# A change to a kernel

A Trainium2 kernel in raw Bass for eight cores. Each change is traced through the code before it is run; then its result is given, and at the end why.

## The inputs

From the reference program:

~~~python
kernel_name = 'mk_adj_resnorm_d1_adj_256_2a7fae'
_drawn_inputs = setup_inputs
def setup_inputs(seed: int = 0):
    np.random.seed(seed)
    _w = jnp.asarray
    def _rec_inputs():
        import jax
        import jax.numpy as jnp
        _gk = jax.random.key(seed)
        x = -0.0005207 + 1.001 * jax.random.normal(jax.random.fold_in(_gk, 1), (8, 2048, 256), jnp.float32)
        _w = (1.0 + jnp.arange(2048, dtype=jnp.float32)) ** -0.5
        _w = _w / _w.mean()
        _pij = jnp.clip(0.0078125 * _w[:, None] * _w[None, :], 0.0, 1.0)
        _a = jax.random.uniform(jax.random.fold_in(_gk, 2), (8, 2048, 2048)) < _pij
        adj = _a.astype(jnp.int32)
        return x, adj
    x, adj = _rec_inputs()
    def _L0_gnn_setup():
        import jax, jax.numpy as jnp
        import numpy as np
        B, N, D = (8, 1024, 256)
        H, HO = (4, 64)
        T = 5
        NEG = -1000000000.0
        EPS = 1e-06
        key = jax.random.key(seed)
        ks = jax.random.split(key, 6)
        nodes_embed = jax.random.normal(ks[0], (B, N, D), dtype=jnp.float32)
        node_adj = jax.random.randint(ks[1], (B, N, N), 0, T + 1)
        W = jax.random.normal(ks[2], (H, D, HO), dtype=jnp.float32) * (1.0 / np.sqrt(D))
        a_src = jax.random.normal(ks[3], (H, T, HO), dtype=jnp.float32) * 0.1
        a_dst = jax.random.normal(ks[4], (H, T, HO), dtype=jnp.float32) * 0.1
        bias = jnp.zeros((H, HO), dtype=jnp.float32)
        ln_gamma = jnp.ones((H, HO), dtype=jnp.float32)
        ln_beta = jnp.zeros((H, HO), dtype=jnp.float32)
        return {'nodes_embed': nodes_embed, 'node_adj': node_adj, 'W': W, 'a_src': a_src, 'a_dst': a_dst, 'bias': bias, 'ln_gamma': ln_gamma, 'ln_beta': ln_beta}
    _L0_gnn_all = _L0_gnn_setup()
    _L0_gnn_in = {k: v for k, v in _L0_gnn_all.items() if k in ('W', 'a_src', 'a_dst', 'bias', 'ln_gamma', 'ln_beta', )}
    del _L0_gnn_all
    return {
        "x": x,
        "adj": adj,
        "L0_gnn_W": _L0_gnn_in["W"],
        "L0_gnn_a_src": _L0_gnn_in["a_src"],
        "L0_gnn_a_dst": _L0_gnn_in["a_dst"],
        "L0_gnn_bias": _L0_gnn_in["bias"],
        "L0_gnn_ln_gamma": _L0_gnn_in["ln_gamma"],
        "L0_gnn_ln_beta": _L0_gnn_in["ln_beta"],
    }
def setup_inputs(seed=0):
    import zlib
    import numpy as np
    out = dict(_drawn_inputs(seed))
    spreads = {'L0_gnn_bias': (0.0, 0.1), 'L0_gnn_ln_gamma': (1.0, 0.2), 'L0_gnn_ln_beta': (0.0, 0.1)}
    factors = {}
    for name, (base, spread) in spreads.items():
        noise = np.random.default_rng([zlib.crc32(name.encode()), seed]).standard_normal(out[name].shape)
        drawn = base * np.exp(spread * noise) if base else spread * noise
        out[name] = jnp.asarray(drawn.astype(out[name].dtype))
    for name, factor in factors.items():
        out[name] = (out[name] * factor).astype(out[name].dtype)
    return out
~~~

## The kernel

This version passes the check below. Parts that the changes do not touch are left out, as marked.

~~~python
import numpy as np
from contextlib import ExitStack
import concourse.bass as bass
from concourse import mybir
F32 = mybir.dt.float32
F16 = mybir.dt.float16
BF16 = mybir.dt.bfloat16
F8 = mybir.dt.float8e4
U32 = mybir.dt.uint32
I32 = mybir.dt.int32
ALU = mybir.AluOpType
ACT = mybir.ActivationFunctionType
AX = mybir.AxisListType
CORES = 8
P = 128
EDGE4 = 0x38383838
NOT_EDGE4 = 0xC7C7C7C7
BIG = 2.0 ** 100
# ... lines 19 to 25 left out
SPAN_LIMIT = 11.0
LOW_LIMIT = 60.0
SIZE_LIMIT = 1e6
# ... lines 29 to 40 stand in the diff
    def rebase(self, base):
        self.base, self.n = base, 0
    def chain(self, eng, ins):
        ins.then_inc(self.sem, 1)
        self.n += 1
        eng.wait_ge(self.sem, self.base + self.n)
def wait(eng, sem, value):
# ... lines 48 to 57 stand in the diff
    TILES = N // P
    Q = TILES // 4
    HALF = N // HALVES
    HT = HALF // P
    UNITS = HALVES * H
    E1 = HO + 1
    SC = 2 * H
    WE = D + SC
    assert (N, D, H, HO) == (2048, 256, 4, 64) and TILES * SC == P
    TAIL = [(0, 4), (4, 4)]
    ctx = ExitStack()
    with ctx:
        def sb(name, shape, dt=F32):
            return ctx.enter_context(nc.sbuf_tensor(name, shape, dt))
        def sem(name):
            return ctx.enter_context(nc.semaphore(name))
        Mt = sb("Mt", [P, HALVES, Q, HALF, 4], F8)
        Gm = sb("Gm", [P, MASK_SLOTS, HALF, 4], F8)
# ... lines 76 to 81 stand in the diff
        xr = xT[:].rearrange("p q k i -> p (q k i)").rearrange("p (t d) -> p t d", d=D)
        low = sb("low", [P, HT, E1])
# ... lines 84 to 89 stand in the diff
        rowsS = sb("rowsS", [P, P])
        dd = sb("dd", [P, H, TILES])
        sm = sb("sm", [P, H, TILES])
        hf = sb("hf", [P, H, E1])
        hpart = sb("hpart", [P, H, E1], BF16)
        hs = sb("hs", [P, H, E1], BF16)
        gammaB = sb("gammaB", [P, D])
        betaB = sb("betaB", [P, D])
        biasB = sb("biasB", [P, D])
# ... lines 99 to 103 left out
        pm = sb("pm", [P, 2 * SC])
        mx = sb("mx", [2 * SC, 1])
        mmb = sb("mmb", [P, 2 * SC])
        rd = sb("rd", [P, HT])
        st = sb("st", [P, HT * 2, 6])
        lnT = sb("lnT", [P, 3, HT * 2])
# ... lines 110 to 116 stand in the diff
        rs2 = sb("rs2", [P, HT])
        rst = sb("rst", [P, HT])
        rsh = sb("rsh", [P, HT])
# ... lines 120 to 123 left out
        xpart = sb("xpart", [P, KB, Q])
# ... lines 125 to 129 left out
        acc = ctx.enter_context(nc.psum_tensor("acc", [P, 8, 512], F32))
        tiles = acc[:].rearrange("p b (t e) -> p (b t) e", t=2)
        SPREAD, MISC = 4, 6
        rows_d = nc.dram_tensor("score_rows", [P, P], F32).ap()
        w_in = sem("w_in")
        we_in = sem("we_in")
        a_in = sem("a_in")
        const_in = sem("const_in")
        x_in = [sem(f"x_in{j}") for j in range(Q)]
        adj_in = [sem(f"adj_in{m}") for m in range(HALVES * Q)]
# ... lines 140 to 149 stand in the diff
        sB_set = sem("sB_set")
        s_full = sem("s_full")
        s_out = sem("s_out")
# ... lines 153 to 169 left out
        x_prep = sem("x_prep")
        u_done = sem("u_done")
        v_cmp = sem("v_cmp")
        gl_done = sem("gl_done")
# ... lines 174 to 178 left out
        res = sem("res")
        var2 = sem("var2")
# ... lines 181 to 183 left out
        vart = sem("vart")
# ... lines 185 to 193 left out
        def edge_words(m):
            return Mt[:, m // Q, m % Q].rearrange("p i c -> p (i c)").bitcast(U32)
        def mask_words(t, k):
            return t[:, k % MASK_SLOTS].rearrange("p i c -> p (i c)").bitcast(U32)
        def rows_of(t):
            return t[0].rearrange("(t p) d -> p t d", p=P)
        cmp_count = [sum(sum(c > 0 for c in DVE_SHARE[m]) for m in range(n)) for n in range(UNITS + 1)]
        ln_index = {(half, h0): half * 2 + i for half in range(HALVES) for i, (h0, _) in enumerate(LN_HEADS[half])}
# ... lines 202 to 207 stand in the diff
            for j in range(2, Q):
                sp.dma_start(xT[:, j], x_cols[j]).then_inc(x_in[j], 16)
            sp.wait_ge(rows_set, 1)
# ... lines 211 to 213 left out
            def load_scores(n):
                half, h = n // H, n % H
# ... lines 216 to 218 left out
                src = flat[h, 0:1, half * HALF:(half + 1) * HALF]
# ... lines 220 to 222 left out
            for dst, src in ((biasB, bias), (gammaB, gamma), (betaB, beta)):
                sp.dma_start(dst[:], src.rearrange("(o h) e -> o (h e)", o=1).to_broadcast([P, D])).then_inc(const_in, 16)
            sp.wait_ge(h_full, TILES)
            sp.wait_ge(sB_full, 4)
            sp.wait_ge(x_summed, Q)
            for half in range(HALVES):
                sp.dma_start(xr[:, half * HT:(half + 1) * HT, :], rows_of(x)[:, half * HT:(half + 1) * HT, :]
                             ).then_inc(xr_in[half], 16)
            for n in range(H, UNITS):
                load_scores(n)
            def store(ready, value, t0, nt):
                sp.wait_ge(ready, value)
                sp.dma_start(rows_of(out)[:, t0:t0 + nt, :], xr[:, t0:t0 + nt, :]).then_inc(y_out, 16)
            store(y_done, 1, 0, HT)
# ... lines 237 to 252 stand in the diff
            pool.wait_ge(made, 1)
            def load_edges(m):
                pool.dma_start(Mt[:, m // Q, m % Q], adj_cols[m]).then_inc(adj_in[m], 16)
# ... lines 256 to 263 stand in the diff
                return G.tensor_tensor(lo, t, hi, ALU.subtract)
            def residual_in(half):
                pool.wait_ge(xr_in[half], 16)
                for t in range(half * HT, (half + 1) * HT, 2):
                    v = xr[:, t:t + 2, :]
                    chain(G.tensor_tensor(v, v, betaB[:].unsqueeze(1).to_broadcast([P, 2, D]), ALU.add))
            def head_apply(half, h0):
                nh, index = dict(LN_HEADS[half])[h0], ln_index[half, h0]
# ... lines 272 to 274 left out
                for h in range(h0, h0 + nh):
                    each = lambda t: t[:, index, h - h0:k:nh].unsqueeze(2).to_broadcast(shape)
                    v = hx[:, half * HT:(half + 1) * HT, h, 0:HO]
                    y = xr[:, half * HT:(half + 1) * HT, h * HO:(h + 1) * HO]
                    chain(G.tensor_tensor(v, v, each(lnM), ALU.subtract))
                    chain(G.tensor_tensor(v, v, each(rs1), ALU.mult))
                    chain(G.tensor_tensor(v, v, gammaB[:, h * HO:(h + 1) * HO].unsqueeze(1).to_broadcast(shape), ALU.mult))
                    last = G.tensor_tensor(y, y, v, ALU.add)
                    if h < h0 + nh - 1:
                        chain(last)
                last.then_inc(res, 1)
# ... lines 286 to 289 left out
            for q in range(Q):
                pool.wait_ge(h_out, FEATURE_ORDER.index(4 * q + 3) + 1)
                chain(operands(0, 0, 4 * q, 4))
                operands(0, 1, 4 * q, 4).then_inc(x_prep0, 1)
                pool.wait_ge(x_prep0, q + 1)
            load_edges(7)
# ... lines 296 to 302 stand in the diff
            residual_in(1)
            head_apply(0, 0)
            head_apply(0, 2)
# ... lines 306 to 308 left out
        def _(act):
            act.dma_start(wc[:], w_cols).then_inc(w_in, 16)
            def sum_features(j):
                act.wait_ge(x_in[j], 16)
                junk = Gm[:, j].rearrange("p i c -> p (i c)").bitcast(F32).rearrange("p (k i) -> p k i", k=KB)
                for kb in range(KB):
                    last = nc.scalar.activation(junk[:, kb], xT[:, j, kb, :], ACT.Copy,
                                                accum_out=xpart[:, kb, j:j + 1])
                last.then_inc(x_summed, 1)
            def compare(n, q):
# ... lines 319 to 326 left out
                wait(act, gl_done, k - 3)
                for c in range(4 - DVE_SHARE[n][q]):
                    last = nc.scalar.activation(Us[q][:, :, c], sB[:, h, :], ACT.Relu,
                                                bias=dpos[:, h, 4 * q + c:4 * q + c + 1], scale=BIG, saturate=False)
                last.then_inc(u_done, 1)
            def deviation(src, dst, src_sem, dst_sem, value, eps):
                act.wait_ge(src_sem, value)
                nc.scalar.activation(dst, src, ACT.Sqrt, bias=eps[:, 0:1], scale=1.0).then_inc(dst_sem, 1)
            def head_deviation(half, h0):
                index, k = ln_index[half, h0], HT * dict(LN_HEADS[half])[h0]
                deviation(lnV[:, index, 0:k], rs1[:, index, 0:k], var1, std1, index + 1, epsH)
            def normalise(half, t0, nt, rs, value):
                act.wait_ge(nm_done, value)
                for t in range(t0, t0 + nt):
                    v = xr[:, half * HT + t, :]
                    last = nc.scalar.activation(v, v, ACT.Identity, bias=nmr[:, half, t:t + 1], scale=rs[:, t:t + 1])
# ... lines 343 to 345 left out
            for j in range(Q):
                sum_features(j)
            for n in range(UNITS):
                for q in range(Q):
# ... lines 350 to 352 left out
                        for dst, src, scale in ((Bx[:, 0], dd[:], 1.0), (Bx[:, 1], dd[:], SLOPE), (rowf[:], sm[:], SLOPE - 1.0)):
                            nc.scalar.activation(dst, src, ACT.Exp, scale=scale).then_inc(exp_done, 1)
                    if (n, q) == (4, 0):
# ... lines 356 to 364 stand in the diff
                deviation(mvh[:, t0:t0 + nt, 1], rsh[:, t0:t0 + nt], varh, stdh, g + 1, epsH)
                deviation(mvt[:, t0:t0 + nt, 1], rst[:, t0:t0 + nt], vart, stdt, g + 1, epsO)
                if g == 0:
# ... lines 368 to 378 stand in the diff
                    last = nc.tensor.matmul(acc[:, MISC, at:at + 4], wc[:, g, kb * P:(kb + 1) * P], ac[:, g, :],
                                            start=True, stop=True)
            last.then_inc(ws_full, 1)
            pe.wait_ge(ws_done, 1)
            def spread_scores(h, c):
                pe.wait_ge(x_in[c], 16)
                for kb in range(KB):
                    w = We[:, kb, D + 2 * h:D + 2 * h + 1].to_broadcast([P, P])
                    last = nc.tensor.matmul(acc[:, SPREAD + c, :], w, xT[:, c, kb, :], start=(kb == 0), stop=(kb == KB - 1))
                last.then_inc(sB_full, 1)
            def scores(q):
                pe.wait_ge(x_in[q], 16)
                for c in range(4):
                    for kb in range(KB):
                        last = nc.tensor.matmul(acc[:, MISC + q % 2, c * SC:(c + 1) * SC], xT[:, q, kb, c * P:(c + 1) * P],
                                                We[:, kb, D:WE], start=(kb == 0), stop=(kb == KB - 1))
                last.then_inc(s_full, 1)
            def project(i):
                t = FEATURE_ORDER[i]
                cols = WE if t >= HT else D
                wait(pe, h_out, i - 3)
                pe.wait_ge(x_in[t // 4], 16)
                for kb in range(KB):
                    last = nc.tensor.matmul(acc[:, i % 4, 0:cols], xT[:, t // 4, kb, t % 4 * P:(t % 4 + 1) * P],
                                            We[:, kb, 0:cols], start=(kb == 0), stop=(kb == KB - 1))
# ... lines 404 to 413 left out
            nc.tensor.transpose(acc[0:2 * SC, MISC, 0:P], pm[:], ident[:]).then_inc(pm_turned, 1)
            nc.tensor.transpose(acc[:, MISC + 1, 0:P], sd[:].rearrange("p h s t -> p (h s t)"), ident[:]).then_inc(sd_turned, 1)
# ... lines 416 to 428 left out
            for kb in range(KB):
                last = nc.tensor.matmul(acc[:, MISC + 1, 0:D], xtot[:, kb:kb + 1].to_broadcast([P, P]), We[:, kb, 0:D],
                                        start=(kb == 0), stop=(kb == KB - 1))
            last.then_inc(mean_full, 1)
            pe.wait_ge(h_out, TILES)
            def sums(n, q):
                h, k = n % H, 4 * n + q
                pe.wait_ge(gl_done, k + 1)
                if n == 0:
                    pe.wait_ge(x_prep0, q + 1)
                elif n < H and q % 2 == 0:
                    pe.wait_ge(x_prep, 2 * (n - 1) + q // 2 + 1)
# ... lines 441 to 446 left out
                for t in range(HT):
                    to = tiles[:, 8 * (n % 2) + t]
                    for c in range(4):
# ... lines 450 to 455 stand in the diff
                                         skip_group_check=True)
                        last = nc.tensor.matmul(to[:, E1:2 * E1], lower, v[:, 3 * E1:4 * E1], start=False,
                                                stop=(q == Q - 1 and c == 3), skip_group_check=True)
                    if q == Q - 1:
                        last = nc.tensor.matmul(to[:, 0:E1], ones[:], hs[:, h, :], start=False, stop=True, skip_group_check=True)
                    if t % 4 == 3:
                        last.then_inc(used, 1)
            for n in range(UNITS):
                for q in range(Q):
# ... lines 465 to 467 left out
            nc.tensor.matmul(acc[0:1, 0, 0:1], guard[:, 0:1], guard[:, 1:2], start=True, stop=True).then_inc(flag_sum, 1)
        @block.vector
        def _(dve):
# ... lines 471 to 473 left out
            def chain(ins):
                vs.chain(dve, ins)
            def take_scores(q):
                dve.wait_ge(s_full, q + 1)
                src = acc[:, MISC + q % 2, 0:4 * SC].rearrange("p (t h s) -> p h s t", t=4, h=H)
                V.tensor_scalar(sd[:, :, :, 4 * q:4 * q + 4], src, QUANTUM, QUANTUM, ALU.add, ALU.subtract).then_inc(s_out, 1)
                dve.wait_ge(s_out, q + 1)
                positions(q)
            def take_spread(h):
                for c in range(2):
                    dve.wait_ge(sB_full, 2 * h + c + 1)
                    V.tensor_scalar(sB[:, h, 512 * c:512 * (c + 1)], acc[:, SPREAD + c, :], QUANTUM, QUANTUM,
                                    ALU.add, ALU.subtract).then_inc(sB_set, 1)
            def positions(q):
                V.tensor_scalar(dpos[:, :, 4 * q:4 * q + 4], sd[:, :, 1, 4 * q:4 * q + 4], BIG, None, ALU.mult).then_inc(d_done, 1)
            def take_features(i):
                t = FEATURE_ORDER[i]
                dve.wait_ge(h_full, i + 1)
                last = V.tensor_copy(hx[:, t, :, 0:HO], acc[:, i % 4, 0:D].rearrange("p (h e) -> p h e", h=H))
                if t >= HT:
                    last = V.tensor_scalar(sd[:, :, :, t], acc[:, i % 4, D:WE].rearrange("p (h s) -> p h s", s=2), QUANTUM, QUANTUM,
                                           ALU.add, ALU.subtract)
                last.then_inc(h_out, 1)
            def compare(n, q):
                h = n % H
                if DVE_SHARE[n][q] == 0:
# ... lines 500 to 504 left out
                for c in range(4 - DVE_SHARE[n][q], 4):
# ... lines 506 to 509 left out
            def masks(n, q):
                m, k = n // H * Q + q, 4 * n + q
                if n % H == 0:
                    dve.wait_ge(adj_in[m], 16)
                wait(dve, v_cmp, compares[0])
# ... lines 515 to 521 stand in the diff
                chain(V.tensor_tensor(seen[:], edge_words(0) if m == 1 else seen[:], edge_words(m), ALU.bitwise_or))
            def evacuate(n, t0, nt):
                half, h = n // H, n % H
                a = tiles[:, 8 * (n % 2) + t0:8 * (n % 2) + t0 + nt]
                factors = rowf[:, h, half * HT + t0:half * HT + t0 + nt].unsqueeze(2).to_broadcast([P, nt, E1])
                w = low[:, t0:t0 + nt]
                dve.wait_ge(used, 8 * n + 6 + (t0 + nt) // 4)
                chain(V.tensor_tensor(w, a[:, :, E1:2 * E1], factors, ALU.mult))
                chain(V.tensor_tensor(a[:, :, 0:E1], a[:, :, 0:E1], w, ALU.add))
            def finish(n, t0, nt):
                half, h = n // H, n % H
                a = tiles[:, 8 * (n % 2) + t0:8 * (n % 2) + t0 + nt]
                v, r = a[:, :, 0:HO], rd[:, t0:t0 + nt]
                chain(V.reciprocal(r, a[:, :, HO]))
                chain(V.tensor_tensor(v, v, r.unsqueeze(2).to_broadcast([P, nt, HO]), ALU.mult))
                chain(V.tensor_tensor(v, v, biasB[:, h * HO:(h + 1) * HO].unsqueeze(1).to_broadcast([P, nt, HO]), ALU.add))
                dst = hx[:, half * HT + t0:half * HT + t0 + nt, h, 0:HO]
                last = V.scalar_tensor_tensor(dst, v, 0.0, dst, ALU.max, ALU.add)
# ... lines 540 to 549 left out
            def head_stats(half, h0):
                nh, index = dict(LN_HEADS[half])[h0], ln_index[half, h0]
                k = HT * nh
                for i in range(k):
                    last = V.bn_stats(st[:, i, :], hx[:, half * HT + i // nh, h0 + i % nh, 0:HO])
                chain(last)
                V.tensor_tensor(lnT[:, 0, 0:k], st[:, 0:k, 1], st[:, 0:k, 4], ALU.subtract)
                V.tensor_tensor(lnT[:, 1, 0:k], st[:, 0:k, 2], st[:, 0:k, 5], ALU.add)
                chain(V.tensor_tensor(lnT[:, 2, 0:k], st[:, 0:k, 1], st[:, 0:k, 4], ALU.add))
                V.tensor_scalar(lnM[:, index, 0:k], lnT[:, 2, 0:k], 0.5, None, ALU.mult)
                chain(V.tensor_tensor(lnT[:, 0, 0:k], lnT[:, 0, 0:k], lnT[:, 0, 0:k], ALU.mult))
                chain(V.scalar_tensor_tensor(lnT[:, 1, 0:k], lnT[:, 0, 0:k], HO / 4.0, lnT[:, 1, 0:k], ALU.mult, ALU.add))
                V.tensor_scalar(lnV[:, index, 0:k], lnT[:, 1, 0:k], 1.0 / HO, None, ALU.mult).then_inc(var1, 1)
            def head_factors(half, h0):
# ... lines 564 to 575 stand in the diff
                dve.wait_ge(std_sem, value)
                r = rs[:, t0:t0 + nt]
                chain(V.reciprocal(r, r))
                V.scalar_tensor_tensor(nmr[:, half, t0:t0 + nt], m[:, t0:t0 + nt, 0], -1.0, r, ALU.mult, ALU.mult
                                       ).then_inc(nm_done, 1)
            def largest(i, t0, nt):
                V.tensor_reduce(guard[:, 12 + i:13 + i], hx[:, t0:t0 + nt, :, 0:HO], AX.XYZ, ALU.max, apply_absolute_value=True)
            def mean_parts():
                dve.wait_ge(mean_full, 1)
                dve.wait_ge(made, 1)
                V.tensor_scalar(place[:, 0:1], ident[:, 1:2], ident[:, 2:3], -1.0, ALU.add, ALU.mult)
                V.tensor_scalar(place[:, 1:2], ident[:, 2:3], -1.0, None, ALU.mult)
                V.tensor_tensor(place[:, 2:3], ident[:, 0:1], ident[:, 1:2], ALU.add)
                chain(V.tensor_scalar(hf[:, :, 0:HO], acc[:, MISC + 1, 0:D].rearrange("p (h e) -> p h e", h=H), TINY, None, ALU.mult))
                V.tensor_tensor(place[:, 2:3], place[:, 2:3], ident[:, 2:3], ALU.add)
                chain(V.tensor_copy(hpart[:], hf[:]))
                chain(V.scalar_tensor_tensor(hf[:], hpart[:], place[:, 0:1], hf[:], ALU.mult, ALU.add))
                chain(V.tensor_copy(hpart[:], hf[:]))
                chain(V.scalar_tensor_tensor(hf[:], hpart[:], place[:, 1:2], hf[:], ALU.mult, ALU.add))
                V.tensor_scalar(hs[:], hf[:], place[:, 2:3], None, ALU.mult).then_inc(hs_done, 1)
            def score_guard():
                V.tensor_tensor(guard[:, 4:8], mmb[:, 1:SC:2], mmb[:, SC + 1:2 * SC:2], ALU.add)
                chain(V.tensor_tensor(guard[:, 8:12], mmb[:, SC:2 * SC:2], mmb[:, 1:SC:2], ALU.subtract))
# ... lines 599 to 605 left out
            def edge_guard():
                chain(V.tensor_scalar(seen[:], seen[:], NOT_EDGE4, None, ALU.bitwise_and))
                chain(V.tensor_reduce(guard[:, 3:4], seen[:], AX.X, ALU.max))
# ... lines 609 to 616 stand in the diff
            V.memset(hx[:, :, :, HO:E1], 1.0)
# ... lines 618 to 623 stand in the diff
            take_scores(0)
            take_scores(1)
            for i in range(4):
# ... lines 627 to 629 left out
            dve.wait_ge(x_summed, Q)
            V.tensor_reduce(xtot[:], xpart[:], AX.X, ALU.add).then_inc(xtot_done, 1)
# ... lines 632 to 640 left out
            V.tensor_reduce(pm[:, 0:SC], view, AX.X, ALU.max)
            V.tensor_reduce(pm[:, SC:2 * SC], view, AX.X, ALU.min, negate=True).then_inc(pm_done, 1)
            take_features(8)
            dve.wait_ge(pm_turned, 1)
            V.tensor_reduce(mx[:], acc[0:2 * SC, MISC, 0:P], AX.X, ALU.max).then_inc(mx_done, 1)
            dve.wait_ge(sd_turned, 1)
            V.tensor_copy(rowsS[:], acc[:, MISC + 1, 0:P]).then_inc(rows_set, 1)
# ... lines 648 to 650 left out
            top = mmb[:, 1:SC:2].unsqueeze(2).to_broadcast([P, H, TILES])
            V.tensor_tensor(dd[:], sd[:, :, 1, :], top, ALU.subtract)
            V.tensor_tensor(sm[:], sd[:, :, 0, :], top, ALU.add).then_inc(dd_done, 1)
            V.tensor_scalar(dneg[:], sd[:, :, 1, :], -1.0, None, ALU.mult)
# ... lines 655 to 658 left out
            V.tensor_scalar(Bx[:], Bx[:], SCALE, None, ALU.mult).then_inc(bx_done, 1)
# ... lines 660 to 672 left out
            for n in range(1, UNITS):
                compare(n, 0)
                masks(n, 0)
                if n == 1:
# ... lines 677 to 682 stand in the diff
                    unit(n - 1)
                if n == 4:
# ... lines 685 to 690 stand in the diff
                compare(n, 2)
                masks(n, 2)
                if n < 6:
                    unit(n - 1)
# ... lines 695 to 706 stand in the diff
                    head_stats(0, n - 2)
                if n == 5:
# ... lines 709 to 716 stand in the diff
                evacuate(n, t0, nt)
                finish(n, t0, nt)
                for t in ts:
                    last = V.bn_stats(st[:, t, :], hx[:, HT + t, h, 0:HO])
                chain(last)
                for t in ts:
                    last = V.bn_aggr(mvh[:, t, :], st[:, t, :])
                last.then_inc(varh, 1)
                dve.wait_ge(varh, g + 1)
                for t in ts:
                    v = hx[:, HT + t, h, 0:HO]
                    last = V.scalar_tensor_tensor(v, v, mvh[:, t, 0:1], g_last, ALU.subtract, ALU.mult)
                chain(last)
                dve.wait_ge(stdh, g + 1)
                chain(V.reciprocal(rsh[:, t0:t0 + nt], rsh[:, t0:t0 + nt]))
                for t in ts:
# ... lines 733 to 740 stand in the diff
                v = xr[:, HT + t, :]
                last = V.tensor_scalar(v, v, rst[:, t:t + 1], nmr[:, 1, t:t + 1], ALU.mult, ALU.add)
                if t % 2 == 1:
# ... lines 744 to 750 stand in the diff
    KB = D // P
    TILES = N // P
    ES = 2 * TY
    SC = H * ES
    ctx = ExitStack()
    with ctx:
        def sb(name, shape, dt=F32):
            return ctx.enter_context(nc.sbuf_tensor("g_" + name, shape, dt))
        def psum(name, shape):
            return ctx.enter_context(nc.psum_tensor("g_" + name, shape, F32))
        def sem(name):
            return ctx.enter_context(nc.semaphore("g_" + name))
        hx = sb("hx", [P, TILES, H, HO])
        ho = sb("ho", [P, TILES, D])
        sc = sb("sc", [P, TILES, SC])
        rows = sb("rows", [SC, N])
        dB = sb("dB", [P, TY, N])
        adjI = sb("adjI", [P, N], I32)
# ... lines 769 to 773 left out
        xin = sb("xin", [P, D])
# ... lines 775 to 778 left out
        aa = sb("aa", [SC, HO])
# ... lines 780 to 791 left out
        mv = sb("mv", [P, 2])
# ... lines 793 to 799 left out
        rows_out, y_out = sem("rows_out"), sem("y_out")
# ... lines 801 to 827 left out
                for r in range(TILES):
                    unit(b * (H * TILES) + (r + h * TILES), h, r)
        block = ctx.enter_context(nc.Block())
# ... lines 831 to 836 stand in the diff
                for h in range(H):
                    for s, a in enumerate((a_src, a_dst)):
                        at = h * ES + s * TY
                        sp.dma_start(aa[at:at + TY, :], a[h]).then_inc(const_in, 16)
                for dst, src in ((gammaB, gamma), (betaB, beta), (biasB, bias)):
                    sp.dma_start(dst[:], src.rearrange("(o h) e -> o (h e)", o=1).to_broadcast([P, D])
                                 ).then_inc(const_in, 16)
                sp.sem_inc(rows_free, 1)
                for b in range(NB):
# ... lines 846 to 851 left out
                    sp.dma_start(rows_d, rows[:]).then_inc(rows_out, 16)
                    sp.wait_ge(rows_out, (b + 1) * 16)
                    sp.sem_inc(rows_free, 1)
                    for h in range(H):
# ... lines 856 to 858 left out
                        for r in range(TILES):
                            sp.wait_ge(adj_taken, b * (H * TILES) + (r + h * TILES) + 1)
                            settled(sp)
                            sp.dma_start(adjI[:], tile_of(adj, b, r)).then_inc(adj_in, 16)
                    for r in range(TILES):
# ... lines 864 to 867 left out
                        sp.wait_ge(y_done, v + 1)
                        settled(sp)
                        sp.dma_start(tile_of(out, b, r), y[:]).then_inc(y_out, 16)
# ... lines 871 to 880 stand in the diff
                nc.gpsimd.affine_select(out=ident[:], in_=ident[:], compare_op=ALU.not_equal, fill=1.0,
                                        base=0, pattern=[[-1, P]], channel_multiplier=1).then_inc(made, 1)
                pool.wait_ge(made, 1)
# ... lines 884 to 888 left out
                    for r in range(TILES):
                        rstd(b * TILES + r, var2_done, rs2_done)
            pool.nop()
# ... lines 892 to 897 stand in the diff
                                         accum_out=den[:, 0:1]).then_inc(p_done, 1)
                    act.wait_ge(pt_full, u + 1)
                    nc.scalar.copy(probT[:], tr[:].rearrange("p b i -> p (b i)")).then_inc(pt_out, 1)
                for b in range(NB):
                    units(b, unit)
            act.nop()
# ... lines 904 to 909 stand in the diff
                for kb in range(KB):
                    for h in range(H):
                        nc.tensor.transpose(tr[0:HO, kb, h * P:(h + 1) * P], Wf[:, kb, h, :], ident[:])
                nc.tensor.transpose(tr[0:HO, KB, 0:SC], aa[:], ident[0:SC, 0:SC]).then_inc(w_turned, 1)
                pe.wait_ge(w_taken, 1)
                for kb in range(KB):
                    for h in range(H):
                        at = kb * SC + h * ES
                        last = nc.tensor.matmul(pr[:, 0, at:at + ES], wT[:, kb, h * P:(h + 1) * P],
# ... lines 919 to 921 left out
                def project(v):
                    pe.wait_ge(x_in, (v + 1) * 16)
                    for kb in range(KB):
                        last = nc.tensor.transpose(tr[:, 0, kb * P:(kb + 1) * P], xin[:, kb * P:(kb + 1) * P], ident[:])
                    last.then_inc(x_turned, 1)
                    pe.wait_ge(xT_done, v + 1)
                    for kb in range(KB):
                        flags = dict(start=(kb == 0), stop=(kb == KB - 1))
                        nc.tensor.matmul(pr[:, 0, 0:D], xT[:, kb], Wf[:, kb].rearrange("p h e -> p (h e)"), **flags)
                    for kb in range(KB):
                        flags = dict(start=(kb == 0), stop=(kb == KB - 1))
                        nc.tensor.matmul(pr[:, 1, 0:SC], xT[:, kb], Ws[:, kb], **flags)
                    for kb in range(KB):
                        flags = dict(start=(kb == 0), stop=(kb == KB - 1))
                        last = nc.tensor.matmul(ao[0:SC, 0:P], Ws[:, kb], xT[:, kb], **flags)
# ... lines 937 to 952 left out
            pe.nop()
        @block.vector
# ... lines 955 to 960 stand in the diff
                V.tensor_copy(aT[:], tr[0:HO, KB, 0:SC])
                V.tensor_copy(wT[:], tr[0:HO, 0:KB, :]).then_inc(w_taken, 1)
                dve.wait_ge(we_full, 1)
                V.tensor_copy(Ws[:], pr[:, 0, 0:KB * SC].rearrange("p (k s) -> p k s", k=KB)).then_inc(we_done, 1)
                def norm(s, t, width, eps, index, var_sem, rs_sem):
                    s.chain(dve, V.bn_stats(st[:], t[:]))
                    settled(dve)
                    s.chain(dve, V.bn_aggr(mv[:], st[:]))
                    V.tensor_scalar(vv[:], mv[:, 1:2], eps, None, ALU.add).then_inc(var_sem, 1)
                    dve.wait_ge(rs_sem, index + 1)
                    s.chain(dve, V.tensor_scalar(t[:], t[:], mv[:, 0:1], rs[:, 0:1], ALU.subtract, ALU.mult))
                def unit(s, u, h, r):
# ... lines 973 to 976 left out
                    for t in range(TY):
                        to = wt if t == 0 else part
                        s.chain(dve, V.tensor_scalar(part[:], dB[:, t, :], es[:, t:t + 1], None, ALU.add))
                        s.chain(dve, V.scalar_tensor_tensor(to[:], adjF[:], t + 1.0, part[:], ALU.is_equal, ALU.mult))
                        if t:
                            s.chain(dve, V.tensor_tensor(wt[:], wt[:], part[:], ALU.add))
                    s.chain(dve, V.scalar_tensor_tensor(wt[:], wt[:], SLOPE, wt[:], ALU.mult, ALU.max))
                    s.chain(dve, V.tensor_scalar(part[:], adjF[:], 0.0, NEG, ALU.is_equal, ALU.mult))
                    s.chain(dve, V.tensor_tensor(wt[:], wt[:], part[:], ALU.add))
# ... lines 986 to 998 left out
                for b in range(NB):
                    dve.wait_ge(rows_free, b + 1)
                    settled(dve)
                    for t in range(TILES):
                        v = b * TILES + t
                        dve.wait_ge(x_turned, v + 2)
                        V.tensor_copy(xT[:], tr[:, 0, 0:D].rearrange("p (k i) -> p k i", k=KB)).then_inc(xT_done, 1)
# ... lines 1006 to 1009 left out
                        V.tensor_copy(rows[:, bass.ds(t * P, P)], ao[0:SC, 0:P]).then_inc(h_taken, 1)
# ... lines 1011 to 1034 left out
def kernel(x, adj, L0_gnn_W, L0_gnn_a_src, L0_gnn_a_dst, L0_gnn_bias, L0_gnn_ln_gamma, L0_gnn_ln_beta):
    import concourse.bacc as bacc
    from concourse.bass_utils import run_bass_kernel_spmd
    x, adj, w, a_src, a_dst = (np.asarray(a) for a in (x, adj, L0_gnn_W, L0_gnn_a_src, L0_gnn_a_dst))
    _, N, D = x.shape
    H, _, HO = w.shape
    KB, HALF = D // P, N // HALVES
    Q = N // (4 * P)
    x_cols = x.reshape(CORES, Q, 512, KB, P).transpose(0, 1, 4, 3, 2)
    adj_cols = adj.reshape(CORES, HALVES, HALF, Q, 4, P).transpose(0, 1, 3, 5, 2, 4).reshape(CORES, HALVES * Q, P, HALF, 4)
# ... lines 1045 to 1055 left out
    res = run_bass_kernel_spmd(nc, maps, core_ids=list(range(CORES)))
    return np.concatenate([res.results[c]["out"] for c in range(CORES)], axis=0)
~~~

## The check

Each version is built for the chip and then run in the instruction-level simulator with its race detector on. The run must end, and the outputs must be finite and agree with the reference within bounds. A version can fail by a data race, a semaphore race, a deadlock, NaN or inf, wrong values, a read of memory that it has not written, or a refusal by the build. The simulator fills memory that was never written with NaN and refuses most reads of bytes that still belong to an earlier tile.

## Change 1, to the kernel above

~~~diff
--- before.py
+++ after.py
@@ -29,12 +29,14 @@
 H_LIMIT = 15.9
 HALVES = 2
 WARM_BEATS = 80
-DVE_SHARE = [(0, 0, 0, 0)] + [(0, 1, 0, 1)] * 7
+DVE_SHARE = [(0, 0, 0, 0)] * 8
+WHOLE_HEADS = (1,)
 FEATURE_ORDER = list(range(8, 16)) + list(range(8))
 MASK_SLOTS = 4
 LN_HEADS = [[(0, 2), (2, 2)], [(0, 2), (2, 1)]]
 UNIT_STEPS = 28
 OUT_STEPS = 4
+FIRST_STORES = 16 * 4
 class Steps:
     def __init__(self, sem):
         self.sem, self.base, self.n = sem, 0, 0
@@ -48,10 +50,10 @@
     if value > 0:
         eng.wait_ge(sem, value)
 def adj_resnorm(nc, x, adj, x_cols, adj_cols, w, w_rows, w_cols, a_cols, a_src, a_dst, bias, gamma, beta, out):
-    with nc.sbuf_tensor("flag", [1, 1], I32) as flag:
-        fast_pass(nc, flag, x, x_cols, adj_cols, w_rows, w_cols, a_cols, bias, gamma, beta, out)
-        general_pass(nc, flag, x, adj, w, a_src, a_dst, bias, gamma, beta, out)
-def fast_pass(nc, flag, x, x_cols, adj_cols, w_rows, w_cols, a_cols, bias, gamma, beta, out):
+    with nc.sbuf_tensor("flag", [1, 1], I32) as flag, nc.semaphore("y_out") as stored:
+        fast_pass(nc, flag, stored, x, x_cols, adj_cols, w_rows, w_cols, a_cols, bias, gamma, beta, out)
+        general_pass(nc, flag, stored, x, adj, w, a_src, a_dst, bias, gamma, beta, out)
+def fast_pass(nc, flag, y_out, x, x_cols, adj_cols, w_rows, w_cols, a_cols, bias, gamma, beta, out):
     _, N, D = x.shape
     H, HO = gamma.shape
     KB = D // P
@@ -76,6 +78,7 @@
         Lm = sb("Lm", [P, MASK_SLOTS, HALF, 4], F8)
         Us = [sb(f"Us{i}", [P, HALF, 4], F8) for i in range(Q)]
         Xh = [sb(f"Xh{i}", [P, TILES, 4 * E1], F16) for i in range(H)]
+        Xw = {h: sb(f"Xw{h}", [P, TILES, 2 * E1], F16) for h in WHOLE_HEADS}
         sB = sb("sB", [P, H, HALF])
         hx = sb("hx", [P, TILES, H, E1])
         xT = sb("xT", [P, Q, KB, 512])
@@ -84,6 +87,7 @@
         Tt = sb("Tt", [P, TILES // 2, E1])
         We = sb("We", [P, KB, WE])
         wc = sb("wc", [P, H // 2, D])
+        aa = sb("aa", [P, H // 2, 2])
         ac = sb("ac", [P, H // 2, 4])
         ones = sb("ones", [P, P], BF16)
         ident = sb("ident", [P, P])
@@ -110,7 +114,7 @@
         lnM = sb("lnM", [P, 4, HT * 2])
         lnV = sb("lnV", [P, 4, HT * 2])
         rs1 = sb("rs1", [P, 4, HT * 2])
-        st2 = sb("st2", [P, HT, 6])
+        st2 = sb("st2", [P, HT, 12])
         mv = sb("mv", [P, HT, 2])
         mvt = sb("mvt", [P, HT, 2])
         mvh = sb("mvh", [P, HT, 2])
@@ -140,10 +144,10 @@
         rows_out = sem("rows_out")
         sB_in = [sem(f"sB_in{n}") for n in range(UNITS)]
         xr_in = [sem(f"xr_in{i}") for i in range(HALVES)]
-        y_out = sem("y_out")
         made = sem("made")
         dset = sem("dset")
-        ac_clear = sem("ac_clear")
+        ones_set = sem("ones_set")
+        ac_set = sem("ac_set")
         ws_full = sem("ws_full")
         ws_done = sem("ws_done")
         sB_full = sem("sB_full")
@@ -202,6 +206,7 @@
         block = ctx.enter_context(nc.Block())
         @block.sync
         def _(sp):
+            sp.dma_start(aa[:], a_cols.rearrange("i e g s -> (i e) g s")).then_inc(a_in, 16)
             for j in range(2):
                 sp.dma_start(xT[:, j], x_cols[j]).then_inc(x_in[j], 16)
             sp.dma_start(We[:, :, 0:D], w_rows).then_inc(we_in, 16)
@@ -237,16 +242,12 @@
             store(y_done, 2, HT, 4)
             store(y_last, 1, HT + 4, 2)
             store(y_last, 2, HT + 6, 2)
-            sp.wait_ge(y_out, 16 * 4)
         @block.gpsimd
         def _(pool):
             ps = Steps(p_step)
             G = nc.gpsimd
             def chain(ins):
                 ps.chain(pool, ins)
-            pool.wait_ge(ac_clear, 1)
-            for i in range(2):
-                pool.dma_start(ac[i * HO:(i + 1) * HO, :, 2 * i:2 * i + 2], a_cols[i]).then_inc(a_in, 16)
             chain(G.memset(ident[:], 0.0))
             G.affine_select(out=ident[:], in_=ident[:], compare_op=ALU.not_equal, fill=1.0,
                             base=0, pattern=[[-1, P]], channel_multiplier=1).then_inc(made, 1)
@@ -256,8 +257,12 @@
             def operands(h, j, t0, nt):
                 ts = slice(t0, t0 + nt)
                 t = Tt[:, 0:nt]
-                hi = Xh[h][:, ts, 2 * E1 * j:2 * E1 * j + E1]
-                lo = Xh[h][:, ts, 2 * E1 * j + E1:2 * E1 * (j + 1)]
+                if h not in WHOLE_HEADS:
+                    hi, lo = Xh[h][:, ts, 2 * E1 * j:2 * E1 * j + E1], Xh[h][:, ts, 2 * E1 * j + E1:2 * E1 * (j + 1)]
+                elif j == 0:
+                    hi, lo = Xh[h][:, ts, 0:E1], Xh[h][:, ts, 2 * E1:3 * E1]
+                else:
+                    hi, lo = Xw[h][:, ts, 0:E1], Xw[h][:, ts, E1:2 * E1]
                 factors = Bx[:, j, h, ts].unsqueeze(2).to_broadcast([P, nt, E1])
                 chain(G.tensor_tensor(t, hx[:, ts, h, :], factors, ALU.mult))
                 chain(G.tensor_scalar(hi, t, 1.0, 0.0, ALU.mult, ALU.add))
@@ -296,7 +301,13 @@
             for h in range(1, H):
                 for g in range(2):
                     chain(operands(h, 0, 8 * g, 8))
-                    operands(h, 1, 8 * g, 8).then_inc(x_prep, 1)
+                    last = operands(h, 1, 8 * g, 8)
+                    if h in WHOLE_HEADS:
+                        chain(last)
+                        ts = slice(8 * g, 8 * g + 8)
+                        last = G.tensor_scalar(Xh[h][:, ts].rearrange("p t (s j e) -> p t s j e", s=2, j=2)[:, :, :, 1],
+                                               Xw[h][:, ts].rearrange("p t (s e) -> p t s e", s=2), -1.0, 0.0, ALU.mult, ALU.add)
+                    last.then_inc(x_prep, 1)
                     pool.wait_ge(x_prep, 2 * (h - 1) + g + 1)
             pool.wait_ge(const_in, 16 * 3)
             residual_in(0)
@@ -356,9 +367,10 @@
                         head_deviation(0, 0)
                     if (n, q) == (6, 0):
                         head_deviation(0, 2)
-                    if (n, q) == (7, 1):
+                    if (n, q) == (7, 0):
                         head_deviation(1, 0)
-            head_deviation(1, 2)
+                    if (n, q) == (7, 2):
+                        head_deviation(1, 2)
             deviation(mv[:, :, 1], rs2[:], var2, std2, 1, epsO)
             normalise(0, 0, HT, rs2, 1)
             for g, (t0, nt) in enumerate(TAIL):
@@ -368,11 +380,11 @@
                     normalise(1, t0, nt, rst, 2)
         @block.tensor
         def _(pe):
-            pe.wait_ge(ac_clear, 1)
+            pe.wait_ge(ones_set, 1)
             for _ in range(WARM_BEATS):
                 nc.tensor.matmul(acc[:, MISC + 1, 0:P], ones[:], ones[:], start=True, stop=True)
             pe.wait_ge(w_in, 16)
-            pe.wait_ge(a_in, 32)
+            pe.wait_ge(ac_set, 2)
             for kb in range(KB):
                 for g in range(H // 2):
                     at = SC * kb + 4 * g
@@ -450,6 +462,15 @@
                         upper, lower = (m[:, k % MASK_SLOTS, t * P:(t + 1) * P, c] for m in (Gm, Lm))
                         v = Xh[h][:, 4 * q + c]
                         first = q == 0 and c == 0 and t % 2 == 0
+                        if h in WHOLE_HEADS:
+                            edges, w = Mt[:, n // H, q, t * P:(t + 1) * P, c], Xw[h][:, 4 * q + c]
+                            nc.tensor.matmul(to[:, 0:2 * E1], upper, v[:, 0:2 * E1], start=first, stop=False, skip_group_check=True)
+                            nc.tensor.matmul(to[:, 0:2 * E1], upper, v[:, 2 * E1:4 * E1], start=False, stop=False,
+                                             skip_group_check=True)
+                            nc.tensor.matmul(to[:, E1:2 * E1], edges, w[:, 0:E1], start=False, stop=False, skip_group_check=True)
+                            last = nc.tensor.matmul(to[:, E1:2 * E1], edges, w[:, E1:2 * E1], start=False,
+                                                    stop=(q == Q - 1 and c == 3), skip_group_check=True)
+                            continue
                         nc.tensor.matmul(to[:, 0:E1], upper, v[:, 0:E1], start=first, stop=False, skip_group_check=True)
                         nc.tensor.matmul(to[:, 0:E1], upper, v[:, E1:2 * E1], start=False, stop=False, skip_group_check=True)
                         nc.tensor.matmul(to[:, E1:2 * E1], lower, v[:, 2 * E1:3 * E1], start=False, stop=False,
@@ -515,7 +536,10 @@
                 wait(dve, used, 2 * (k - MASK_SLOTS) + 2)
                 dve.wait_ge(u_done, k + 1)
                 u = Us[q][:].rearrange("p i c -> p (i c)").bitcast(U32)
-                V.tensor_tensor(mask_words(Gm, k), u, edge_words(m), ALU.bitwise_and)
+                last = V.tensor_tensor(mask_words(Gm, k), u, edge_words(m), ALU.bitwise_and)
+                if n % H in WHOLE_HEADS:
+                    last.then_inc(gl_done, 1)
+                    return
                 V.scalar_tensor_tensor(mask_words(Lm, k), u, 0xFFFFFFFF, edge_words(m), ALU.bitwise_xor,
                                        ALU.bitwise_and).then_inc(gl_done, 1)
             def look(m):
@@ -564,12 +588,13 @@
                 index, k = ln_index[half, h0], HT * dict(LN_HEADS[half])[h0]
                 dve.wait_ge(std1, index + 1)
                 V.reciprocal(rs1[:, index, 0:k], rs1[:, index, 0:k]).then_inc(ln1, 1)
-            def out_stats(half, t0, nt, m, var_sem, value):
+            def out_stats(half, t0, nt, i, cols):
                 for t in range(t0, t0 + nt):
-                    last = V.bn_stats(st2[:, t, :], xr[:, half * HT + t, :])
+                    last = V.bn_stats(st2[:, t, 6 * i:6 * i + 6], xr[:, half * HT + t, cols])
                 chain(last)
+            def out_variance(t0, nt, parts, m, var_sem, value):
                 for t in range(t0, t0 + nt):
-                    last = V.bn_aggr(m[:, t, :], st2[:, t, :])
+                    last = V.bn_aggr(m[:, t, :], st2[:, t, 0:6 * parts])
                 last.then_inc(var_sem, 1)
                 dve.wait_ge(var_sem, value)
             def out_factors(half, t0, nt, m, rs, std_sem, value):
@@ -609,8 +634,8 @@
                 chain(V.tensor_scalar(guard[:, 3:4], guard[:, 3:4], 0.0, None, ALU.is_gt))
                 chain(V.tensor_reduce(guard[:, 0:1], viol[:], AX.X, ALU.max))
                 V.tensor_tensor(guard[:, 0:1], guard[:, 0:1], guard[:, 3:4], ALU.max).then_inc(flag_in, 1)
-            V.memset(ones[:], 1.0)
-            V.memset(ac[:], 0.0).then_inc(ac_clear, 1)
+            V.memset(ones[:], 1.0).then_inc(ones_set, 1)
+            V.memset(ac[:], 0.0)
             V.memset(viol[:], 0.0)
             V.memset(epsH[:], EPS_HEAD)
             V.memset(epsO[:], EPS_OUT)
@@ -618,6 +643,10 @@
             V.memset(hf[:, :, HO:E1], N * TINY)
             V.memset(guard[:], 1.0).then_inc(dset, 1)
             dve.wait_ge(dset, 1)
+            dve.wait_ge(a_in, 16)
+            for i in range(2):
+                rows = slice(i * HO, (i + 1) * HO)
+                V.tensor_copy(ac[rows, :, 2 * i:2 * i + 2], aa[rows]).then_inc(ac_set, 1)
             dve.wait_ge(ws_full, 1)
             V.tensor_copy(We[:, :, D:WE], acc[:, MISC, 0:KB * SC].rearrange("p (k c) -> p k c", k=KB)).then_inc(ws_done, 1)
             take_spread(0)
@@ -677,6 +706,11 @@
                     look(3)
                 if n == 2:
                     score_guard()
+                if n == 7:
+                    head_factors(1, 0)
+                    dve.wait_ge(res, 2)
+                    out_stats(0, 0, HT, 0, slice(0, D))
+                    out_variance(0, HT, 1, mv, var2, 1)
                 compare(n, 1)
                 masks(n, 1)
                 if n >= 6:
@@ -685,6 +719,7 @@
                     look(4)
                     head_factors(0, 0)
                 if n == 6:
+                    head_stats(1, 0)
                     head_factors(0, 2)
                 if n == 7:
                     head_stats(1, 2)
@@ -695,12 +730,8 @@
                 if n == 4:
                     look(5)
                     look(6)
-                if n == 6:
-                    head_stats(1, 0)
                 if n == 7:
-                    head_factors(1, 0)
-                    dve.wait_ge(res, 2)
-                    out_stats(0, 0, HT, mv, var2, 1)
+                    head_factors(1, 2)
                 compare(n, 3)
                 masks(n, 3)
                 if n in (2, 4):
@@ -709,8 +740,9 @@
                     look(7)
                     edge_guard()
             n, h = UNITS - 1, H - 1
-            head_factors(1, 2)
             out_factors(0, 0, HT, mv, rs2, std2, 1)
+            dve.wait_ge(res, 4)
+            out_stats(1, 0, HT, 0, slice(0, h * HO))
             g_last = gammaB[:, h * HO:(h + 1) * HO]
             for g, (t0, nt) in enumerate(TAIL):
                 ts = range(t0, t0 + nt)
@@ -733,8 +765,8 @@
                     y = xr[:, HT + t, h * HO:(h + 1) * HO]
                     last = V.scalar_tensor_tensor(y, hx[:, HT + t, h, 0:HO], rsh[:, t:t + 1], y, ALU.mult, ALU.add)
                 chain(last)
-                dve.wait_ge(res, 4)
-                out_stats(1, t0, nt, mvt, vart, g + 1)
+                out_stats(1, t0, nt, 1, slice(h * HO, D))
+                out_variance(t0, nt, 2, mvt, vart, g + 1)
                 out_factors(1, t0, nt, mvt, rst, stdt, g + 1)
             dve.wait_ge(nm_done, 1 + len(TAIL))
             for t in ts:
@@ -744,7 +776,7 @@
                     last.then_inc(y_last, 1)
             dve.wait_ge(flag_sum, 1)
             V.tensor_copy(flag[:], acc[0:1, 0, 0:1]).then_inc(flag_set, 1)
-def general_pass(nc, flag, x, adj, w, a_src, a_dst, bias, gamma, beta, out):
+def general_pass(nc, flag, stored, x, adj, w, a_src, a_dst, bias, gamma, beta, out):
     NB, N, D = x.shape
     H, _, HO = w.shape
     TY = a_src.shape[1]
@@ -831,6 +863,7 @@
         @block.sync
         def _(sp):
             with sp.If(sp.value_load(flag[0:1, 0:1]) != 0):
+                sp.wait_ge(stored, FIRST_STORES)
                 for kb in range(KB):
                     sp.dma_start(Wf[:, kb], w[:, kb * P:(kb + 1) * P, :].rearrange("h p e -> p h e")
                                  ).then_inc(const_in, 16)
@@ -871,10 +904,12 @@
                         sp.wait_ge(y_out, (v + 1) * 16)
                         settled(sp)
                 sp.wait_ge(y_out, NB * TILES * 16)
+            sp.wait_ge(stored, FIRST_STORES)
             sp.nop()
         @block.gpsimd
         def _(pool):
             with pool.If(pool.value_load(flag[0:1, 0:1]) != 0):
+                pool.wait_ge(stored, FIRST_STORES)
                 nc.gpsimd.memset(ident[:], 0.0)
                 nc.gpsimd.memset(mhalf[:], -0.5).then_inc(start_step, 1)
                 pool.wait_ge(start_step, 1)
@@ -892,6 +927,7 @@
         @block.scalar
         def _(act):
             with act.If(act.value_load(flag[0:1, 0:1]) != 0):
+                act.wait_ge(stored, FIRST_STORES)
                 def unit(u, h, r):
                     act.wait_ge(w_done, u + 2)
                     nc.scalar.activation(prob[:], wt[:], ACT.Exp, bias=nmax[:, 0:1], scale=1.0,
@@ -904,6 +940,7 @@
         @block.tensor
         def _(pe):
             with pe.If(pe.value_load(flag[0:1, 0:1]) != 0):
+                pe.wait_ge(stored, FIRST_STORES)
                 pe.sem_inc(x_turned, 1)
                 pe.wait_ge(made, 1)
                 pe.wait_ge(const_in, 16 * (KB + 2 * H + 3))
@@ -955,6 +992,7 @@
         def _(dve):
             V = nc.vector
             with dve.If(dve.value_load(flag[0:1, 0:1]) != 0):
+                dve.wait_ge(stored, FIRST_STORES)
                 for s in (h_taken, w_done, adj_taken):
                     dve.sem_inc(s, 1)
                 dve.wait_ge(w_turned, 1)
~~~

### Trace

1. The hunks, in order.
- Constants: `DVE_SHARE` becomes all zeros; `WHOLE_HEADS = (1,)` and `FIRST_STORES = 64` appear.
- `y_out` is created in `adj_resnorm` and passed to both passes.
- New buffers: `Xw` (f16 [P,16,130]) and `aa` ([P,2,2]); `st2` grows to 12 columns.
- Semaphores: `ac_clear` goes; `ones_set` and `ac_set` come.
- SP loads `aa`, and its last `y_out` wait goes. Pool loses its two `ac` DMAs and the wait before them.
- `operands` and the `x_prep` loop place head 1 in a different layout with a negated copy.
- ACT moves two `head_deviation` calls. PE waits on `ones_set` and `ac_set`, and head 1 gets its own matmuls.
- DVE `masks` skips `Lm` for head 1. `out_stats` is split, and several LN steps move earlier.
- The general pass waits `stored >= 64` on every engine.

2. Start-up. Who writes `ac` before PE reads it? `V.memset(ac[:], 0.0)` runs first, then DVE waits `dset`, which a later memset raises. The Trainium skill's PSUM page calls VectorE's queue strict FIFO, and the old code already let a later memset's increment cover `ones`. DVE then waits `a_in` 16, the single DMA's full count, and two copies on partitions 0–63 and 64–127 each raise `ac_set`. PE waits 2, so both are in. The shapes are `ac[rows, :, 2i:2i+2]` = [64,2,2] and `aa[rows]` = [64,2,2]. The source `(i e) g s` has 2·64 rows, and since the old `a_cols[i]` matched [64,2,2], the sizes agree. The warm beats read only `ones`, which `ones_set` covers. No printed wait on `ac_clear` survives.

3. Could DVE's `a_in` wait form a cycle? SP issues the `aa` DMA first and with no wait. It closes there.

4. `DVE_SHARE` zero. DVE `compare` tests `== 0`, as it already did for q = 0 and 2. `wait(dve, v_cmp, compares[0])` has value 0, and the helper skips it. ACT's loop `range(4 - 0)` writes all four columns of `Us[q]`, and `u_done` still rises once per (n,q). The lines of ACT's `compare` before `gl_done` are left out.

5. Head 1 operands on Pool. Strips of `Xh[1]`, E1 = 65: j = 0 writes hi at 0:65 and lo at 130:195. j = 1 writes `Xw` 0:65 and 65:130. Then `chain(last)` waits for that lo, and the tensor_scalar writes −`Xw` into [:, :, :, 1], which is 65:130 (s=0) and 195:260 (s=1). Out and in are both [P,8,2,65], three free dims, in SBUF. All 260 columns are written. Only that final op raises `x_prep`, so counts stay 2(h−1)+g+1: 1 and 2 for h = 1. PE at n = 1 waits 1 at q = 0 and 2 at q = 2, each covering eight tiles of both `Xh` and `Xw`.

6. Arithmetic on PE. lower = edges − upper, so columns 65:130 receive upper·(−hi1 −lo1) + edges·(hi1 + lo1). That is the lower sum. Is cancellation harmful? The same f16 values are subtracted, so only fp32 rounding of about 1e-7 of the total remains. `rowf` scales it, but for an upper edge the j=1 term times `rowf` is below its j=0 term, so the noise stays small relative to the row. Rows with no edges give exact zeros, so the `hs` fallback is untouched.

7. PSUM bits. Tiles t and t+1 share a bank. For t even at q = 0, c = 0, `start=first` clears the bank and writes columns 0:130. The later three matmuls accumulate on set bits. For t odd, the first matmul has no start, finds cleared bits at 256:386 and overwrites. 130 columns fit the 256-column half. `continue` skips only the rest of the c body; `last` is set, and the `hs` matmul and the `used` increments (2 per k) follow as before.

8. Does PE read `Mt` before the DMA lands? For n = 1, PE waits `gl_done` k+1 = 5+q. DVE raised it after `masks(0,q)` waited `adj_in[q]`. For n = 5, `masks(4,q)` waited `adj_in[4+q]`. Nothing printed rewrites `Mt`. The slots hold edges as 0x38 = 1.0 in F8, per `EDGE4`. In `masks`, the head-1 branch raises `gl_done` once, on the op that reads `Us` and writes `Gm`, so ACT's `gl_done` k−3 wait still protects `Us`. `Lm` is not read for head 1.

9. LN order. `var1` rises at `head_stats(0,0)`, (0,2), (1,0), (1,2): 1 to 4, matching `ln_index`. At n = 6, `unit(5)` precedes `head_stats(1,0)`, so heads 0 and 1 of half 1 are finished. ACT at (7,0) waits `var1` 3, raised during n = 6. DVE waits `std1` 3 after `masks(7,0)`, which needs only ACT's (7,0). ACT at (7,2) waits `var1` 4. That comes after `masks(7,1)` and `unit(6)`, needing ACT only to (7,1). DVE's `head_factors(1,2)` follows `masks(7,2)`. Whichever side of `compare` the deviation sits on, there is no cycle.

10. `res`. DVE waits 2 at n = 7; Pool's two half-0 applies depend on factors issued at n = 4 and n = 6, both earlier. The wait for 4 follows `head_factors(1,2)`. It covers heads 0–2 of half 1, exactly columns 0:192.

11. Statistics. `st2[:, t, 0:6]` of half 1 overwrites half 0's after `out_variance` waited `var2`. The tail writes 6:12 from columns 192:256 after `chain(last)`, then aggregates 12 with counts 192 and 64. bn_stats records carry counts, as `head_stats` offsets 1, 2, 4, 5 suggest, so unequal parts combine. The Trainium skill does not say how bn_aggr weights them; this is a small remaining risk.

12. Stores. Does removing the SP wait expose reused SBUF? Four stores give 64. Every engine's If body waits `stored >= 64` before touching memory, and SP waits again at the end. 64 is the final value, so no smaller set of increments can meet it. The semaphore outlives the fast pass.

13. Space: growth is 4160 + 16 + 192 bytes. Large printed buffers come to roughly 180 KB against about 208 KiB, so there is room.

14. Weighing. No step ended in a fault. The riskiest new access is PE reading `Mt` as a stationary operand, closed by `pe.wait_ge(gl_done, k + 1)` behind `adj_in`. Next come the deferred stores, closed by `stored`. Left-out lines and bn_aggr weighting leave some doubt. The forecast is that the version should pass.

Verdict before the run: it passes the check (chance of passing: 86 in 100).

### Result

The version passed the check. It also gave the right result on a Trainium2 chip.

## Why change 1 passed

A near version failed with a data race:

~~~text
PsumBankConflict: PSUM bank conflict (core 0): PE WRITE(acc) and the earlier PE WRITE(acc) both use PSUM bank 6, partitions 0-31, and nothing orders them: the earlier instruction is PE instruction #81 and engine PE is only synchronized with PE instructions through #0. PSUM collision: two Tensor Engine matmuls from different row tiles (stationary operands at SBUF partitions 0 and 64, tiling mode 64x128) write the same PSUM bank quadrant (partitions 0-127 and 0-127) without ordering. The PE array runs different row tiles of one tiling mode concurrently; on trn2 this is NRT error 1004 (PSUM_COLLISION) at 4 or more fp32 columns per matmul and silently wrong sums at 1-2 columns.
[cut]
~~~

From that version to this one (the hunks that bear on the fault; 2 others are left out):

~~~diff
--- before.py
+++ after.py
@@ -88,5 +88,6 @@
         We = sb("We", [P, KB, WE])
         wc = sb("wc", [P, H // 2, D])
-        ac = sb("ac", [P, H // 2, 2])
+        aa = sb("aa", [P, H // 2, 2])
+        ac = sb("ac", [P, H // 2, 4])
         ones = sb("ones", [P, P], BF16)
         ident = sb("ident", [P, P])
@@ -204,5 +207,5 @@
         @block.sync
         def _(sp):
-            sp.dma_start(ac[:], a_cols.rearrange("i e g s -> (i e) g s")).then_inc(w_in, 16)
+            sp.dma_start(aa[:], a_cols.rearrange("i e g s -> (i e) g s")).then_inc(a_in, 16)
             for j in range(2):
                 sp.dma_start(xT[:, j], x_cols[j]).then_inc(x_in[j], 16)
@@ -381,9 +384,10 @@
             for _ in range(WARM_BEATS):
                 nc.tensor.matmul(acc[:, MISC + 1, 0:P], ones[:], ones[:], start=True, stop=True)
-            pe.wait_ge(w_in, 32)
+            pe.wait_ge(w_in, 16)
+            pe.wait_ge(ac_set, 2)
             for kb in range(KB):
-                for h in range(H):
-                    at, rows = SC * kb + 2 * h, slice(h % 2 * HO, (h % 2 + 1) * HO)
-                    last = nc.tensor.matmul(acc[:, MISC, at:at + 2], wc[rows, h // 2, kb * P:(kb + 1) * P], ac[rows, h // 2, :],
+                for g in range(H // 2):
+                    at = SC * kb + 4 * g
+                    last = nc.tensor.matmul(acc[:, MISC, at:at + 4], wc[:, g, kb * P:(kb + 1) * P], ac[:, g, :],
                                             start=True, stop=True)
             last.then_inc(ws_full, 1)
@@ -632,4 +636,5 @@
                 V.tensor_tensor(guard[:, 0:1], guard[:, 0:1], guard[:, 3:4], ALU.max).then_inc(flag_in, 1)
             V.memset(ones[:], 1.0).then_inc(ones_set, 1)
+            V.memset(ac[:], 0.0)
             V.memset(viol[:], 0.0)
             V.memset(epsH[:], EPS_HEAD)
@@ -639,4 +644,8 @@
             V.memset(guard[:], 1.0).then_inc(dset, 1)
             dve.wait_ge(dset, 1)
+            dve.wait_ge(a_in, 16)
+            for i in range(2):
+                rows = slice(i * HO, (i + 1) * HO)
+                V.tensor_copy(ac[rows, :, 2 * i:2 * i + 2], aa[rows]).then_inc(ac_set, 1)
             dve.wait_ge(ws_full, 1)
             V.tensor_copy(We[:, :, D:WE], acc[:, MISC, 0:KB * SC].rearrange("p (k c) -> p k c", k=KB)).then_inc(ws_done, 1)
~~~

The place most exposed is the weight fold into PSUM bank `MISC`. There `wc[:, g, kb * P:(kb + 1) * P]` and `ac[:, g, :]` use all 128 partitions, so every matmul occupies the same full-height row tile and queue order suffices. The price is that `ac` must be block-diagonal: `V.memset(ac[:], 0.0)` zeroes it, two copies fill rows 0–63 in columns 0:2 and rows 64–127 in columns 2:4, and `pe.wait_ge(ac_set, 2)` holds PE until both are done. Column 4g+2i+s is the same as 2h+s for h = 2g+i.

The near version sliced `rows` by `h % 2`, giving stationary operands at partitions 0 and 64 and two columns each, all into bank 6. The message reports exactly these two row tiles with nothing ordering them; the pair is likely an even and an odd head of that loop. The rule comes from the message and from the Trainium skill's PSUM page: different row tiles may not write one bank at once. The message says 1–2 columns give silently wrong sums; no chip run of the near version is shown. The kernel before this change already had the 128-row matmul; for this product the change only replaces how `ac` is filled and which waits guard it.

The trace in hindsight. The forecast was right. Step 2 decided it in part: it followed `memset`, `aa`, the two copies and `ac_set` to 2, which keeps the full-height operand valid. No step asked why the product uses 128 rows, and step 14 named the `Mt` read as the riskiest access, so the row-tile hazard was left unexamined. The result settles the doubt of step 11 over combining parts of 192 and 64, to within the check's bounds. Steps 4 and 10 leaned on left-out lines: the first lines of ACT's `compare`, and the waits of `head_apply`. Step 6's claim about `rowf` noise was reasoned rather than measured.

To carry over. When small-K matmuls that share a PSUM bank take their operands from different partition halves, check for row tiles; where zero padding to 128 rows avoids them, check that the zeros and every block are written before PE's wait passes.
